# A change to a kernel

A Trainium2 kernel in raw Bass. Each change is traced through the code before it is run; then its result is given, and at the end why.

## The inputs

The reference program's inputs, by name, type and shape:

~~~text
x: float32 [4, 512, 256]
cond_256: float32 [4, 64]
L0_cond_Wqkv: float32 [768, 256]
L0_cond_bqkv: float32 [768]
L0_cond_Wout: float32 [256, 256]
L0_cond_bout: float32 [256]
L0_cond_Wc1: float32 [256, 320]
L0_cond_bc1: float32 [256]
L0_cond_Wc2: float32 [16, 256]
L0_cond_bc2: float32 [16]
L0_cond_We1: float32 [256, 64]
L0_cond_be1: float32 [256]
L0_cond_We2: float32 [256, 256]
L0_cond_be2: float32 [256]
L0_cond_ln_g: float32 [256]
L0_cond_ln_b: float32 [256]
L1_cond_q_right: float32 [4, 64]
L1_cond_spectral_gate: float32 [1, 1, 1, 64]
~~~

## The kernel

This version passes the check below.

~~~python
from contextlib import ExitStack
import concourse.bass as bass
from concourse import mybir
ALU = mybir.AluOpType
ACT = mybir.ActivationFunctionType
AX_X = mybir.AxisListType.X
F32 = mybir.dt.float32
F32R = mybir.dt.float32r
P = 128
B, S, E = 4, 512, 256
H, HD, CD = 16, 16, 64
KT = E // P
IT = S // P
HG = 4
G = H // HG
GF = HG * HD
VW = 32
FI = 0.3 * 0.7
COH_EPS = 1e-8
LN_EPS = 1e-5
SCALE = float(HD) ** -0.5
PER_BATCH = G * IT * 2
STEPS = B * PER_BATCH
LEAD = 12
TERMS = 3
ROWS = TERMS * HD
HALF_SLOTS = 3
JOB_STEPS = {"q0": -20, "k0": -18, "q1": -6, "k1": -4, "v0": -2, "v1": 4, "coh0": 6, "coh1": 10, "z": 11, "zt": 13,
             "max0": 9, "max1": 17, "max2": 25, "max3": 33, "field": 27,
             "tok0": 24, "tok1": 32, "tok2": 40, "tok3": 48, "back0": 34, "back1": 50, "out0": 52, "out1": 54}
FIRST_STEPS = {"dk1": 0, "q0": 1, "k0": 2, "q1": 3, "k1": 4, "v0": 5, "v1": 6, "cond": 7, "norms": 7, "fpre": 8,
               "max0": 9, "coh0": 10, "coh1": 11, "z": 13, "zt": 15, "fpair": 16, "flog": 18}
BEFORE = ["dq0", "dk0", "dq1"]
EARLY = 14
LATE = ("q0", "q1", "k0", "k1", "out0", "out1")
def jobs_by_step():
    table = {}
    for b in range(B):
        steps = {**JOB_STEPS, **(FIRST_STEPS if b == 0 else {})}
        for name, step in steps.items():
            table.setdefault(PER_BATCH * b + step, []).append((name, b))
    return table
JOBS = jobs_by_step()
LAST_STEP = max(JOBS)
ORDER = [(name, 0) for name in BEFORE] + [job for n in range(LAST_STEP + 1) for job in JOBS.get(n, [])]
PLACE = {job: n for n, job in enumerate(ORDER)}
def weigh_at(n):
    k, odd = divmod(n - LEAD - 3, 2)
    return k if not odd and 0 <= k < STEPS // 2 else None
def events():
    order = []
    for n in range(STEPS + LEAD):
        if n < STEPS:
            order.append(("S", n))
        if n >= LEAD:
            order.append(("T", n - LEAD))
    return order
EVENTS = events()
SLOT = {event: n % 2 if n < LEAD else (n - LEAD + 2) % 3 for n, event in enumerate(EVENTS)}
AHEAD = {event: next((e for e in reversed(EVENTS[:n]) if SLOT[e] == SLOT[event]), None)
         for n, event in enumerate(EVENTS)}
def before_in_bank(job):
    n = PLACE[job]
    if n < EARLY:
        return ORDER[n - 4] if n >= 4 else None
    return ORDER[n - 1] if n > EARLY else last_early(0)
def last_early(bank):
    return ORDER[max(n for n in range(EARLY) if n % 4 == bank)]
ROW_BV, ROW_BOUT, ROW_Q, ROW_GATE, ROW_END = 0, 256, 512, 1024, 1088
SMALL_BE2, SMALL_G, SMALL_B, SMALL_END = 0, 256, 512, 768
COL_BQK, COL_BC1, COL_BE1, COL_DIR, COL_BC2, COL_PART, COL_MASK, COL_END = 0, 4, 6, 8, 12, 13, 17, 19
W64_E1, W64_C1, W64_COND, W64_QR, W64_END = 0, 256, 512, 516, 520
LEFT = [[(1, 0), (-1, 1), (-1, 2), (-1, 3)], [(1, 1), (1, 0), (-1, 3), (1, 2)],
        [(1, 2), (1, 3), (1, 0), (-1, 1)], [(1, 3), (-1, 2), (1, 1), (1, 0)]]
RIGHT = [[(1, 0), (1, 1), (1, 2), (1, 3)], [(-1, 1), (1, 0), (-1, 3), (1, 2)],
         [(-1, 2), (1, 3), (1, 0), (-1, 1)], [(-1, 3), (-1, 2), (1, 1), (1, 0)]]
def wait(eng, sem, value):
    if value > 0:
        eng.wait_ge(sem, value)
def slot_of(half):
    return half % HALF_SLOTS, half // HALF_SLOTS
def build(nc, x, xT, wdirT, wqkvT, wc1T, wc2T, we2T, woutT, w64, rows, small, cols, pe_table, identity, out):
    with ExitStack() as ctx:
        def sb(name, shape, dt=F32):
            return ctx.enter_context(nc.sbuf_tensor(name, shape, dt))
        def sem(name):
            return ctx.enter_context(nc.semaphore(name))
        w_dir = sb("w_dir", [P, KT, 512])
        w_raw = sb("w_raw", [P, KT, 1024])
        w_hi = sb("w_hi", [P, KT, 1024], F32R)
        w_lo = sb("w_lo", [P, KT, 1024], F32R)
        we2 = sb("we2", [P, KT, E])
        wo = sb("wo", [P, KT, E])
        wf = sb("wf", [P, KT, E])
        wc2 = sb("wc2", [P, KT, VW])
        c64 = sb("c64", [CD, W64_END])
        row = sb("row", [P, ROW_END])
        srow = sb("srow", [B, SMALL_END])
        col = sb("col", [P, COL_END])
        nbc2 = sb("nbc2", [P, 1])
        pe_tab = sb("pe_tab", [P, S])
        ident = sb("ident", [P, P])
        x_tok = sb("x_tok", [P, IT, E])
        x_raw = sb("x_raw", [P, KT, S])
        x_hi = sb("x_hi", [P, 2, KT, S], F32R)
        x_lo = sb("x_lo", [P, 2, KT, S], F32R)
        qk_hi = sb("qk_hi", [P, 2, S], F32R)
        qk_lo = sb("qk_lo", [P, 2, S], F32R)
        dir_part = sb("dir_part", [P, 2, S], F32R)
        stack = sb("stack", [P, 2, HALF_SLOTS * 4, S], F32R)
        vals = sb("vals", [P, IT, H, VW])
        hT = sb("hT", [P, KT, S])
        ez = sb("ez", [P, P])
        coh = sb("coh", [P, 2, IT, H])
        maxima = sb("maxima", [P, 2, 2, 2, IT])
        max_rows = sb("max_rows", [16, P], F32R)
        probs = sb("probs", [P, 4, 2, S])
        v_new = sb("v_new", [P, IT, E])
        v_sum = sb("v_sum", [P, 2, E])
        bv4 = sb("bv4", [P, E])
        o_raw = sb("o_raw", [P, S])
        den = sb("den", [P, IT, HG])
        rden = sb("rden", [P, IT, HG])
        o_tok = sb("o_tok", [P, IT, E])
        oT = sb("oT", [P, KT, S])
        y = sb("y", [P, IT, E])
        q_all = sb("q_all", [P, 2, 2, 4, CD])
        q_ss = sb("q_ss", [P, 2, CD])
        n_sq = sb("n_sq", [CD, 2, 4])
        n_s2 = sb("n_s2", [CD, 2, 2])
        n_ss = sb("n_ss", [CD, 2])
        n_half = sb("n_half", [CD, 2])
        n_ones = sb("n_ones", [CD, P])
        n_diag = sb("n_diag", [CD, 2, CD])
        left = w_raw[:, 0, :].rearrange("p (k c d) -> p k c d", k=4, c=4)
        right = w_raw[:, 1, :].rearrange("p (k c d) -> p k c d", k=4, c=4)
        amap = sb("amap", [P, 4, 4, CD])
        prod = sb("prod", [P, 4, 4, CD])
        hE = sb("hE", [P, KT, B])
        percond = sb("percond", [P, KT, B])
        fld = sb("fld", [B, 3, E])
        fbn = sb("fbn", [B, 6])
        fstat = sb("fstat", [B, 8])
        fexp = sb("fexp", [B, S])
        fpair = sb("fpair", [B, P])
        fpairT = sb("fpairT", [P, B])
        fvec = sb("fvec", [P, KT])
        fa_now = sb("fa_now", [P, S])
        pair_ps = [ctx.enter_context(nc.psum_tensor(f"pair_ps{i}", [P, 2, S], F32)) for i in range(3)]
        o_ps = ctx.enter_context(nc.psum_tensor("o_ps", [P, S], F32))
        job_ps = ctx.enter_context(nc.psum_tensor("job_ps", [P, S], F32))
        scratch = nc.dram_tensor("qk_scratch", (2 * B, 4, P, S), F32, kind="Internal").ap()
        fa_rows = nc.dram_tensor("fa_rows", (B, S), F32, kind="Internal").ap()
        ld_dir, ld_col, ld_qk, ld_wv, ld_wc, ld_ident = map(
            sem, ("ld_dir", "ld_col", "ld_qk", "ld_wv", "ld_wc", "ld_ident"))
        ld_x, ld_w64, ld_row, ld_small, ld_we2, ld_wc2, ld_pe, ld_wo, ld_tok = map(
            sem, ("ld_x", "ld_w64", "ld_row", "ld_small", "ld_we2", "ld_wc2", "ld_pe", "ld_wo", "ld_tok"))
        ones_done, w_split = sem("ones_done"), sem("w_split")
        x_hi_done, x_lo_done = sem("x_hi_done"), sem("x_lo_done")
        job_filled = sem("job_filled")
        dir_hi_done, dir_lo_done = sem("dir_hi_done"), sem("dir_lo_done")
        q_hi_done, q_lo_done = sem("q_hi_done"), sem("q_lo_done")
        side_written = [sem(f"side_written{side}") for side in range(2)]
        stack_loaded = [sem(f"stack_loaded{n}") for n in range(HALF_SLOTS)]
        s_filled, s_reduced, t_filled, exp_done = sem("s_filled"), sem("s_reduced"), sem("t_filled"), sem("exp_done")
        max_rows_done, max_loaded = sem("max_rows_done"), sem("max_loaded")
        av_done, o_raw_done = sem("av_done"), sem("o_raw_done")
        v_new_done, v_ready, v_blank = sem("v_new_done"), sem("v_ready"), sem("v_blank")
        v_step, v_sum_done = sem("v_step"), sem("v_sum_done")
        h_ready, ez_done, coh_done = sem("h_ready"), sem("ez_done"), sem("coh_done")
        norm_step, fvec_done, oT_ready = sem("norm_step"), sem("fvec_done"), sem("oT_ready")
        y_done, out_ready, out_stored, last_filled = (
            sem("y_done"), sem("out_ready"), sem("out_stored"), sem("last_filled"))
        pool_step, diag_done, norms_done = sem("pool_step"), sem("diag_done"), sem("norms_done")
        cond_done, fpre_done, bn_step, fpair_done, fpairT_done = (
            sem("cond_done"), sem("fpre_done"), sem("bn_step"), sem("fpair_done"), sem("fpairT_done"))
        fmax_done, fexp_done, frec_done, fatt_done, fa_written, fa_loaded, wf_done = map(
            sem, ("fmax_done", "fexp_done", "frec_done", "fatt_done", "fa_written", "fa_loaded", "wf_done"))
        def read_out(job):
            name, b = job
            n = int(name[-1]) if name[-1].isdigit() else 0
            return {
                "dq": (dir_lo_done, 2 * n + 1), "dk": (dir_lo_done, 2 * n + 2),
                "q": (q_lo_done, 4 * b + 2 * n + 1), "k": (q_lo_done, 4 * b + 2 * n + 2),
                "v": (v_new_done, 2 * b + n + 1), "max": (max_rows_done, G * b + n + 1),
                "coh": (h_ready, KT * b + n + 1), "z": (ez_done, b + 1), "zt": (coh_done, b + 1),
                "field": (fvec_done, b + 1), "tok": (norm_step, 3 * (G * b + n) + 3),
                "back": (oT_ready, KT * b + n + 1), "out": (out_ready, 2 * b + n + 1),
                "cond": (cond_done, 4), "fpre": (fpre_done, 1), "norms": (norms_done, 1),
                "fpair": (fpairT_done, 1), "flog": (fexp_done, 1),
            }[name.rstrip("0123")]
        def wait_job(eng, job):
            wait(eng, job_filled, PLACE[job] + 1)
        def bank(job):
            n = PLACE[job] % 4 if PLACE[job] < EARLY else 0
            return (job_ps[:, :], o_ps[:, :], pair_ps[2][:, 0, :], pair_ps[2][:, 1, :])[n]
        block = ctx.enter_context(nc.Block())
        @block.sync
        def _(sp):
            dir_w = wdirT.rearrange("(k p) n -> p k n", p=P)
            qkv_w = wqkvT.rearrange("(k p) n -> p k n", p=P)
            sp.dma_start(w_dir[:, :, 0:256], dir_w[:, :, 0:256]).then_inc(ld_dir, 16)
            sp.dma_start(col[:, :], cols).then_inc(ld_col, 16)
            sp.dma_start(w_raw[:, :, 0:2 * E], qkv_w[:, :, 0:2 * E]).then_inc(ld_qk, 16)
            sp.wait_ge(ld_dir, 16)
            sp.dma_start(w_dir[:, :, 256:512], dir_w[:, :, 256:512]).then_inc(ld_dir, 16)
            sp.dma_start(w_raw[:, :, 2 * E:3 * E], qkv_w[:, :, 2 * E:3 * E]).then_inc(ld_wv, 16)
            sp.dma_start(w_raw[:, :, 3 * E:4 * E],
                         wc1T[0:E, :].rearrange("(k p) n -> p k n", p=P)).then_inc(ld_wc, 16)
            sp.dma_start(ident[:, :], identity).then_inc(ld_ident, 16)
            sp.dma_start(c64[:, :], w64).then_inc(ld_w64, 16)
            sp.dma_start(we2[:, :, :], we2T.rearrange("(k p) n -> p k n", p=P)).then_inc(ld_we2, 16)
            sp.dma_start(srow[:, :], small.to_broadcast([B, SMALL_END])).then_inc(ld_small, 16)
            sp.dma_start(row[:, :], rows.to_broadcast([P, ROW_END])).then_inc(ld_row, 16)
            sp.dma_start(pe_tab[:, :], pe_table).then_inc(ld_pe, 16)
            def load_x(b):
                wait(sp, x_lo_done, b)
                if b == 1:
                    wait_job(sp, ("dk1", 0))
                sp.dma_start(x_raw[:, :, :], xT.rearrange("(k p) (b s) -> b p k s", p=P, b=B)[b]).then_inc(ld_x, 16)
            def load_tokens(b):
                wait(sp, y_done, b)
                sp.dma_start(x_tok[:, :, :], x.rearrange("b (i p) e -> b p i e", p=P)[b]).then_inc(ld_tok, 16)
            def write_qk(half):
                dst = scratch[half].rearrange("n p s -> p n s")
                for side in range(2):
                    wait(sp, q_hi_done, 2 * half + side + 1)
                    sp.dma_start(dst[:, 1 + side], qk_hi[:, side].bitcast(F32)).then_inc(side_written[side], 16)
                    wait(sp, q_lo_done, 2 * half + side + 1)
                    sp.dma_start(dst[:, 3 * side], qk_lo[:, side].bitcast(F32)).then_inc(side_written[side], 16)
            def read_stack(half):
                slot, turn = slot_of(half)
                for side in range(2):
                    sp.wait_ge(side_written[side], 32 * (half + 1))
                wait(sp, max_loaded, 16 * max(2 * half - 2, half))
                wait(sp, t_filled, 16 * (half - HALF_SLOTS + 1))
                first = 2 if half == 0 else 0
                if half < HALF_SLOTS:
                    sp.wait_ge(ones_done, 1)
                src = scratch[half].rearrange("n (r a h) s -> a r n h s", r=HD, a=2)
                for a in range(2):
                    for t, (q_part, k_part) in enumerate(((1, 3), (1, 2), (0, 2))):
                        dst = stack[64 * a + t * HD:64 * a + (t + 1) * HD, :, 4 * slot + first:4 * slot + 4, :]
                        sp.dma_start(dst.bitcast(F32), src[a][:, q_part:k_part + 1:k_part - q_part, first:4, :]
                                     ).then_inc(stack_loaded[slot], 16)
            def load_field(b):
                wait(sp, oT_ready, KT * b)
                sp.wait_ge(fa_written, 16)
                sp.dma_start(fa_now[:, :], fa_rows[b:b + 1].to_broadcast([P, S])).then_inc(fa_loaded, 16)
            def store(b):
                for half in range(2):
                    sp.wait_ge(out_ready, 2 * b + half + 1)
                    sp.dma_start(out.rearrange("b (i p) e -> b p i e", p=P)[b][:, 2 * half:2 * half + 2, :],
                                 y[:, 2 * half:2 * half + 2, :]).then_inc(out_stored, 16)
            load_x(1)
            write_qk(0)
            read_stack(0)
            write_qk(1)
            read_stack(1)
            for b in range(B):
                if b + 1 < B:
                    write_qk(2 * b + 2)
                    read_stack(2 * b + 2)
                if b == 0:
                    load_tokens(0)
                    sp.dma_start(wo[:, :, :], woutT.rearrange("(k p) n -> p k n", p=P)).then_inc(ld_wo, 16)
                    sp.wait_ge(fatt_done, 1)
                    sp.dma_start(fa_rows, fexp[:, :]).then_inc(fa_written, 16)
                if b:
                    store(b - 1)
                load_field(b)
                if b + 2 < B:
                    load_x(b + 2)
                if b + 1 < B:
                    write_qk(2 * b + 3)
                    read_stack(2 * b + 3)
                    load_tokens(b + 1)
            store(B - 1)
            sp.wait_ge(out_stored, 32 * B)
        @block.gpsimd
        def _(pool):
            count = [0]
            def chain(ins):
                ins.then_inc(pool_step, 1)
                count[0] += 1
                pool.wait_ge(pool_step, count[0])
            def split_weights(n, c0, c1, loaded):
                pool.wait_ge(loaded, 16)
                nc.gpsimd.tensor_copy(w_hi[:, :, c0:c1], w_raw[:, :, c0:c1]).then_inc(w_split, 1)
                pool.wait_ge(w_split, 2 * n + 1)
                nc.gpsimd.tensor_tensor(w_lo[:, :, c0:c1], w_raw[:, :, c0:c1], w_hi[:, :, c0:c1].bitcast(F32),
                                        ALU.subtract).then_inc(w_split, 1)
            def x_low(b):
                pool.wait_ge(x_hi_done, b + 1)
                nc.gpsimd.tensor_tensor(x_lo[:, b % 2], x_raw[:, :, :], x_hi[:, b % 2].bitcast(F32),
                                        ALU.subtract).then_inc(x_lo_done, 1)
            def sum_values(b):
                pool.wait_ge(v_new_done, 2 * (b + 1))
                wait(pool, fvec_done, b)
                nc.gpsimd.tensor_tensor(v_sum[:, :, :], v_new[:, 0:2], v_new[:, 2:4], ALU.add).then_inc(v_step, 1)
                pool.wait_ge(v_step, 2 * b + 1)
                nc.gpsimd.tensor_tensor(v_sum[:, 0], v_sum[:, 0], v_sum[:, 1], ALU.add).then_inc(v_step, 1)
                pool.wait_ge(v_step, 2 * b + 2)
                nc.gpsimd.tensor_tensor(v_sum[:, 0], v_sum[:, 0], bv4[:, :], ALU.add).then_inc(v_sum_done, 1)
            def values(b, g):
                pool.wait_ge(v_new_done, 2 * (b + 1))
                wait(pool, av_done, IT * (G * (b - 1) + g + 1) if b else 0)
                src = v_new[:, :, g * GF:(g + 1) * GF].rearrange("p i (h d) -> p i h d", h=HG)
                bias = row[:, ROW_BV + g * GF:ROW_BV + (g + 1) * GF].rearrange("p (h d) -> p h d", h=HG)
                nc.gpsimd.tensor_tensor(vals[:, :, g * HG:(g + 1) * HG, 0:HD], src,
                                        bias.unsqueeze(1).to_broadcast([P, IT, HG, HD]), ALU.add).then_inc(v_ready, 1)
            chain(nc.gpsimd.memset(n_half[:, :], -0.5))
            chain(nc.gpsimd.memset(n_ones[:, :], 1.0))
            nc.gpsimd.memset(vals[:, :, :, :], 0.0).then_inc(v_blank, 1)
            pool.wait_ge(v_blank, 1)
            nc.gpsimd.memset(vals[:, :, :, HD:HD + 1], 1.0).then_inc(v_blank, 1)
            pool.wait_ge(v_blank, 2)
            split_weights(0, 0, 2 * E, ld_qk)
            split_weights(1, 2 * E, 3 * E, ld_wv)
            split_weights(2, 3 * E, 4 * E, ld_wc)
            pool.wait_ge(ld_w64, 16)
            q_T = c64[:, W64_COND:W64_END].rearrange("d (n c) -> d n c", n=2)
            chain(nc.gpsimd.tensor_tensor(n_sq[:, :, :], q_T, q_T, ALU.mult))
            chain(nc.gpsimd.tensor_tensor(n_s2[:, :, :], n_sq[:, :, 0:2], n_sq[:, :, 2:4], ALU.add))
            chain(nc.gpsimd.tensor_tensor(n_ss[:, :], n_s2[:, :, 0], n_s2[:, :, 1], ALU.add))
            chain(nc.gpsimd.tensor_scalar(n_ss[:, :], n_ss[:, :], 1e-8, None, ALU.add))
            chain(nc.gpsimd.tensor_tensor(n_ss[:, :], n_ss[:, :], n_half[:, :], ALU.pow))
            pool.wait_ge(ld_ident, 16)
            nc.gpsimd.tensor_tensor(n_diag[:, :, :], ident[0:CD, 0:CD].unsqueeze(1).to_broadcast([CD, 2, CD]),
                                    n_ss[:, :].unsqueeze(2).to_broadcast([CD, 2, CD]), ALU.mult).then_inc(diag_done, 1)
            pool.wait_ge(ld_col, 16)
            chain(nc.gpsimd.tensor_scalar(nbc2[:, :], col[:, COL_BC2:COL_BC2 + 1], -1.0, None, ALU.mult))
            pool.wait_ge(ld_row, 16)
            chain(nc.gpsimd.tensor_scalar(bv4[:, :], row[:, ROW_BV:ROW_BV + E], 4.0, None, ALU.mult))
            x_low(1)
            for g in range(G):
                values(0, g)
            sum_values(0)
            pool.wait_ge(bn_step, 2)
            chain(nc.gpsimd.tensor_scalar(fstat[:, 2:3], fstat[:, 1:2], LN_EPS, None, ALU.add))
            chain(nc.gpsimd.tensor_tensor(fstat[:, 4:5], fstat[:, 2:3], n_half[0:B, 0:1], ALU.pow))
            pool.wait_ge(fpre_done, 1)
            chain(nc.gpsimd.tensor_scalar(fld[:, 1, :], fld[:, 0, :], fstat[:, 0:1], fstat[:, 4:5],
                                          ALU.subtract, ALU.mult))
            chain(nc.gpsimd.tensor_tensor(fld[:, 2, :], fld[:, 1, :], srow[:, SMALL_G:SMALL_G + E], ALU.mult))
            chain(nc.gpsimd.tensor_tensor(fld[:, 1, :], fld[:, 2, :], srow[:, SMALL_B:SMALL_B + E], ALU.add))
            pairs = fld[:, 1, :].rearrange("b (n two) -> b n two", two=2)
            nc.gpsimd.tensor_tensor(fpair[:, :], pairs[:, :, 0], pairs[:, :, 1], ALU.add).then_inc(fpair_done, 1)
            q_in = row[:, ROW_Q:ROW_Q + 2 * E].rearrange("p (n c d) -> p n c d", n=2, c=4)
            pool.wait_ge(norms_done, 1)
            chain(nc.gpsimd.tensor_tensor(q_ss[:, 1, :], q_ss[:, 1, :], row[:, ROW_GATE:ROW_GATE + CD], ALU.mult))
            for n in range(2):
                chain(nc.gpsimd.tensor_tensor(q_all[:, 0, n, :, :], q_in[:, n],
                                              q_ss[:, n, :].unsqueeze(1).to_broadcast([P, 4, CD]), ALU.mult))
            chain(nc.gpsimd.tensor_scalar(q_all[:, 1, :, :, :], q_all[:, 0, :, :, :], -1.0, None, ALU.mult))
            pool.wait_ge(w_split, 6)
            for c in range(4):
                for k in range(4):
                    s, n = LEFT[c][k]
                    nc.gpsimd.tensor_copy(left[:, k, c, :], q_all[:, (1 - s) // 2, 0, n, :]).then_inc(pool_step, 1)
                    s, n = RIGHT[k][c]
                    nc.gpsimd.tensor_copy(right[:, k, c, :], q_all[:, (1 - s) // 2, 1, n, :]).then_inc(pool_step, 1)
                    count[0] += 2
            pool.wait_ge(frec_done, 1)
            nc.gpsimd.tensor_scalar(fexp[:, :], fexp[:, :], fstat[:, 7:8], FI, ALU.mult,
                                    ALU.mult).then_inc(fatt_done, 1)
            pool.wait_ge(pool_step, count[0])
            for k in range(4):
                dst = amap if k == 0 else prod
                chain(nc.gpsimd.tensor_tensor(
                    dst[:, :, :, :], left[:, k].unsqueeze(2).to_broadcast([P, 4, 4, CD]),
                    right[:, k].unsqueeze(1).to_broadcast([P, 4, 4, CD]), ALU.mult))
                if k:
                    chain(nc.gpsimd.tensor_tensor(amap[:, :, :, :], amap[:, :, :, :], prod[:, :, :, :], ALU.add))
            diagonal = amap[:, :, :, :].rearrange("p c k d -> p (c k) d")[:, 0:16:5, :]
            chain(nc.gpsimd.tensor_scalar(diagonal, diagonal, 1.0, None, ALU.add))
            def apply_map(dst, tmp, src, n):
                d4 = dst.rearrange("p i (c d) -> p i c d", c=4)
                t4 = tmp.rearrange("p i (c d) -> p i c d", c=4)
                s4 = src.rearrange("p i (c d) -> p i c d", c=4)
                for k in range(4):
                    yield (d4 if k == 0 else t4, amap[:, :, k].unsqueeze(1).to_broadcast([P, n, 4, CD]),
                           s4[:, :, k].unsqueeze(2).to_broadcast([P, n, 4, CD]))
            tmp = prod[:, :, :, :].rearrange("p a b d -> p a (b d)")
            pool.wait_ge(ld_wo, 16)
            for k, (dst, a, s) in enumerate(apply_map(wf[:, :, :], tmp[:, 0:KT], wo[:, :, :], KT)):
                chain(nc.gpsimd.tensor_tensor(dst, a, s, ALU.mult))
                if k in (1, 2):
                    chain(nc.gpsimd.tensor_tensor(wf[:, :, :], wf[:, :, :], tmp[:, 0:KT], ALU.add))
            nc.gpsimd.tensor_tensor(wf[:, :, :], wf[:, :, :], tmp[:, 0:KT], ALU.add).then_inc(wf_done, 1)
            pool.wait_ge(wf_done, 1)
            def y_map(b):
                pool.wait_ge(ld_tok, 16 * (b + 1))
                chain(nc.gpsimd.tensor_tensor(x_tok[:, :, :], x_tok[:, :, :],
                                              row[:, ROW_BOUT:ROW_BOUT + E].unsqueeze(1).to_broadcast([P, IT, E]),
                                              ALU.add))
                wait(pool, out_stored, 32 * b)
                for k, (dst, a, s) in enumerate(apply_map(y[:, :, :], tmp, x_tok[:, :, :], IT)):
                    chain(nc.gpsimd.tensor_tensor(dst, a, s, ALU.mult))
                    if k in (1, 2):
                        chain(nc.gpsimd.tensor_tensor(y[:, :, :], y[:, :, :], tmp, ALU.add))
                nc.gpsimd.tensor_tensor(y[:, :, :], y[:, :, :], tmp, ALU.add).then_inc(y_done, 1)
            y_map(0)
            for b in range(1, B):
                if b + 1 < B:
                    x_low(b + 1)
                for g in range(3):
                    values(b, g)
                sum_values(b)
                values(b, 3)
                y_map(b)
        @block.scalar
        def _(act):
            def exponentials(t):
                act.wait_ge(t_filled, t + 1)
                if t % 2 == 0:
                    wait(act, av_done, t // 2 - 1)
                ps = pair_ps[SLOT["T", t]]
                nc.scalar.activation(probs[:, t % 4, :, :], ps[:, :, :], ACT.Exp, scale=SCALE).then_inc(exp_done, 1)
            def x_high(b):
                act.wait_ge(ld_x, 16 * (b + 1))
                if b >= 2:
                    wait_job(act, ("coh1", b - 2))
                nc.scalar.activation(x_hi[:, b % 2], x_raw[:, :, :], ACT.Copy).then_inc(x_hi_done, 1)
            def direct_high(job):
                wait_job(act, job)
                side, pair = "qk".index(job[0][1]), int(job[0][2])
                m = COL_PART + 2 * pair + side
                wait(act, dir_lo_done, 2 * pair + side - 1)
                nc.scalar.activation(dir_part[:, side, :], bank(job), ACT.Identity, bias=col[:, m:m + 1],
                                     scale=col[:, COL_MASK + side:COL_MASK + side + 1]).then_inc(dir_hi_done, 1)
            def qk_high(job):
                name, b = job
                side, half = "qk".index(name[0]), int(name[1])
                wait_job(act, job)
                wait(act, side_written[side], 32 * (2 * b + half))
                m = COL_BQK + 2 * side + half
                nc.scalar.activation(qk_hi[:, side, :], bank(job), ACT.Identity,
                                     bias=col[:, m:m + 1]).then_inc(q_hi_done, 1)
            def values(job):
                name, b = job
                half = int(name[1])
                wait_job(act, job)
                wait(act, v_ready, G * b)
                wait(act, v_sum_done, b)
                nc.scalar.activation(v_new[:, 2 * half:2 * half + 2, :],
                                     bank(job).rearrange("p (i e) -> p i e", i=2), ACT.Copy).then_inc(v_new_done, 1)
            def max_row(job):
                name, b = job
                g = int(name[3])
                slot, _ = slot_of(2 * b + g // 2)
                wait_job(act, job)
                wait(act, max_loaded, 16 * (G * b + g))
                nc.scalar.activation(max_rows[:, :], bank(job)[0:16, 0:P], ACT.Copy).then_inc(max_rows_done, 1)
                act.wait_ge(max_rows_done, G * b + g + 1)
                first = 4 * slot + 2 * (g % 2)
                dst = stack[ROWS:64 + ROWS + 1:64, 0, first:first + 2, :].bitcast(F32)
                act.dma_start(dst.rearrange("a h (i p) -> a (h i) p", p=P),
                              max_rows[:, :].bitcast(F32)).then_inc(max_loaded, 16)
            def hidden(job):
                name, b = job
                blk = int(name[3])
                wait_job(act, job)
                if b:
                    wait_job(act, ("z", b - 1))
                nc.scalar.activation(hT[:, blk, :], bank(job), ACT.Tanh,
                                     bias=percond[:, blk, b:b + 1]).then_inc(h_ready, 1)
            def logit_exp(job):
                b = job[1]
                wait_job(act, job)
                if b:
                    wait_job(act, ("zt", b - 1))
                else:
                    act.wait_ge(pool_step, 8)
                nc.scalar.activation(ez[:, :], bank(job)[:, 0:P], ACT.Exp, scale=-1.0,
                                     bias=nbc2[:, 0:1]).then_inc(ez_done, 1)
            def attention_out(gg):
                act.wait_ge(av_done, IT * (gg + 1))
                if gg:
                    wait_job(act, (f"tok{(gg - 1) % G}", (gg - 1) // G))
                nc.scalar.activation(o_raw[:, :], o_ps[:, :], ACT.Copy).then_inc(o_raw_done, 1)
            def condition(job):
                wait_job(act, job)
                for blk in range(KT):
                    nc.scalar.activation(percond[:, blk, :], bank(job)[:, blk * B:(blk + 1) * B], ACT.Identity,
                                         bias=col[:, COL_BC1 + blk:COL_BC1 + blk + 1]).then_inc(cond_done, 1)
                    nc.scalar.activation(hE[:, blk, :], bank(job)[:, (KT + blk) * B:(KT + blk + 1) * B], ACT.Relu,
                                         bias=col[:, COL_BE1 + blk:COL_BE1 + blk + 1]).then_inc(cond_done, 1)
            def field_logits(job):
                wait_job(act, job)
                act.wait_ge(fmax_done, 1)
                nc.scalar.activation(fexp[:, :], bank(job)[0:B, :], ACT.Exp, bias=fstat[:, 5:6],
                                     accum_out=fstat[:, 6:7]).then_inc(fexp_done, 1)
            def evacuate(job):
                kind = job[0].rstrip("0123")
                if kind in ("dq", "dk"):
                    direct_high(job)
                elif kind in ("q", "k"):
                    qk_high(job)
                elif kind == "v":
                    values(job)
                elif kind == "max":
                    max_row(job)
                elif kind == "coh":
                    hidden(job)
                elif kind == "z":
                    logit_exp(job)
                elif kind == "cond":
                    condition(job)
                elif kind == "norms":
                    wait_job(act, job)
                    nc.scalar.activation(q_ss[:, :, :].rearrange("p n d -> p (n d)"), bank(job)[:, 0:P],
                                         ACT.Copy).then_inc(norms_done, 1)
                elif kind == "fpre":
                    wait_job(act, job)
                    act.wait_ge(bn_step, 1)
                    nc.scalar.activation(fld[:, 0, :], bank(job)[0:B, 0:E], ACT.Copy).then_inc(fpre_done, 1)
                elif kind == "fpair":
                    wait_job(act, job)
                    nc.scalar.activation(fpairT[:, :], bank(job)[:, 0:B], ACT.Copy).then_inc(fpairT_done, 1)
                elif kind == "flog":
                    field_logits(job)
            act.dma_start(x_raw[:, :, :], xT.rearrange("(k p) (b s) -> b p k s", p=P, b=B)[0]).then_inc(ld_x, 16)
            act.dma_start(wc2[:, :, :], wc2T.rearrange("(k p) n -> p k n", p=P)).then_inc(ld_wc2, 16)
            x_high(0)
            act.wait_ge(ld_col, 16)
            for name in BEFORE:
                direct_high((name, 0))
            for n in range(LAST_STEP + 1):
                if n % PER_BATCH == 4 and n // PER_BATCH < B - 1:
                    x_high(n // PER_BATCH + 1)
                if LEAD <= n < STEPS + LEAD:
                    exponentials(n - LEAD)
                k = weigh_at(n)
                if k is not None and k % IT == IT - 1:
                    attention_out(k // IT)
                for job in JOBS.get(n, []):
                    evacuate(job)
        @block.vector
        def _(dve):
            def reduce_scores(u):
                dve.wait_ge(s_filled, u + 1)
                gg, pair, i = u // 8, u % 8 // IT, u % IT
                if u % 8 == 0 and gg >= 2:
                    wait_job(dve, (f"max{(gg - 2) % G}", (gg - 2) // G))
                nc.vector.tensor_reduce(maxima[:, gg % 2, :, pair, i], pair_ps[SLOT["S", u]][:, :, :], AX_X,
                                        ALU.max, negate=True).then_inc(s_reduced, 1)
            def direct_low(job):
                side, pair = "qk".index(job[0][1]), int(job[0][2])
                dve.wait_ge(dir_hi_done, 2 * pair + side + 1)
                m = COL_DIR + 2 * pair + side
                nc.vector.scalar_tensor_tensor(out=stack[:, side, pair, :], in0=bank(job), scalar=col[:, m:m + 1],
                                               in1=dir_part[:, side, :].bitcast(F32), op0=ALU.add,
                                               op1=ALU.subtract).then_inc(dir_lo_done, 1)
            def qk_low(job):
                name, b = job
                side, half = "qk".index(name[0]), int(name[1])
                dve.wait_ge(q_hi_done, 4 * b + 2 * half + side + 1)
                m = COL_BQK + 2 * side + half
                nc.vector.scalar_tensor_tensor(out=qk_lo[:, side, :], in0=bank(job), scalar=col[:, m:m + 1],
                                               in1=qk_hi[:, side, :].bitcast(F32),
                                               op0=ALU.add, op1=ALU.subtract).then_inc(q_lo_done, 1)
            def coherence(job):
                b = job[1]
                wait_job(dve, job)
                nc.vector.tensor_scalar(coh[:, b % 2], bank(job)[:, 0:P].rearrange("p (i w) -> p i w", i=IT)[:, :, 0:H],
                                        COH_EPS / (1.0 - FI), (1.0 + COH_EPS) / (1.0 - FI),
                                        ALU.mult, ALU.add).then_inc(coh_done, 1)
            def normalise(job):
                name, b = job
                g = int(name[3])
                wait_job(dve, job)
                t4 = bank(job).rearrange("p (i h w) -> p i h w", i=IT, h=HG)
                dve.wait_ge(coh_done, b + 1)
                nc.vector.tensor_tensor(den[:, :, :], t4[:, :, :, HD],
                                        coh[:, b % 2, :, g * HG:(g + 1) * HG], ALU.mult).then_inc(norm_step, 1)
                dve.wait_ge(norm_step, 3 * (G * b + g) + 1)
                nc.vector.reciprocal(rden[:, :, :], den[:, :, :]).then_inc(norm_step, 1)
                dve.wait_ge(norm_step, 3 * (G * b + g) + 2)
                if b and g % 2 == 0:
                    wait_job(dve, (f"back{g // 2}", b - 1))
                nc.vector.tensor_tensor(
                    o_tok[:, :, g * GF:(g + 1) * GF].rearrange("p i (h d) -> p i h d", h=HG),
                    t4[:, :, :, 0:HD], rden[:, :, :].unsqueeze(3).to_broadcast([P, IT, HG, HD]),
                    ALU.mult).then_inc(norm_step, 1)
            def attention_back(job):
                name, b = job
                blk = int(name[4])
                wait_job(dve, job)
                dve.wait_ge(fvec_done, b + 1)
                dve.wait_ge(fa_loaded, 16 * (b + 1))
                if b:
                    wait_job(dve, ("out1", b - 1))
                nc.vector.scalar_tensor_tensor(out=oT[:, blk, :], in0=fa_now[:, :], scalar=fvec[:, blk:blk + 1],
                                               in1=bank(job), op0=ALU.mult, op1=ALU.add).then_inc(oT_ready, 1)
            def output(job):
                name, b = job
                half = int(name[3])
                if b == B - 1:
                    dve.wait_ge(last_filled, half + 1)
                    ps = pair_ps[0][:, half, :]
                else:
                    wait_job(dve, job)
                    ps = bank(job)
                dve.wait_ge(y_done, b + 1)
                nc.vector.tensor_tensor(
                    y[:, 2 * half:2 * half + 2, :], ps.rearrange("p (i e) -> p i e", i=2),
                    y[:, 2 * half:2 * half + 2, :], ALU.add).then_inc(out_ready, 1)
            def evacuate(job):
                kind = job[0].rstrip("0123")
                if kind in ("dq", "dk"):
                    direct_low(job)
                elif kind in ("q", "k"):
                    qk_low(job)
                elif kind == "zt":
                    coherence(job)
                elif kind == "tok":
                    normalise(job)
                elif kind == "back":
                    attention_back(job)
                elif kind == "out":
                    output(job)
                elif kind == "field":
                    wait_job(dve, job)
                    nc.vector.tensor_copy(fvec[:, :], bank(job)[:, 0:KT]).then_inc(fvec_done, 1)
                elif kind == "fpre":
                    wait_job(dve, job)
                    nc.vector.bn_stats(fbn[:, :], bank(job)[0:B, 0:E]).then_inc(bn_step, 1)
                    dve.wait_ge(bn_step, 1)
                    nc.vector.bn_aggr(fstat[:, 0:2], fbn[:, :]).then_inc(bn_step, 1)
                elif kind == "flog":
                    wait_job(dve, job)
                    nc.vector.tensor_reduce(fstat[:, 5:6], bank(job)[0:B, :], AX_X, ALU.max,
                                            negate=True).then_inc(fmax_done, 1)
                    dve.wait_ge(fexp_done, 1)
                    nc.vector.reciprocal(fstat[:, 7:8], fstat[:, 6:7]).then_inc(frec_done, 1)
            nc.vector.memset(stack[:, 1, 2:, :].bitcast(F32), 1.0).then_inc(ones_done, 1)
            dve.wait_ge(x_hi_done, 1)
            nc.vector.tensor_tensor(x_lo[:, 0], x_raw[:, :, :], x_hi[:, 0].bitcast(F32),
                                    ALU.subtract).then_inc(x_lo_done, 1)
            dve.wait_ge(ld_col, 16)
            for name in ("dq0", "dk0"):
                direct_low((name, 0))
            for n in range(LAST_STEP + 2):
                if n < STEPS:
                    reduce_scores(n)
                if n == 0:
                    direct_low(("dq1", 0))
                for job in JOBS.get(n - 1, []):
                    if job[0] in LATE:
                        evacuate(job)
                for job in JOBS.get(n, []):
                    if job[0] not in LATE:
                        evacuate(job)
        @block.tensor
        def _(pe):
            def claim(job):
                if before_in_bank(job):
                    wait(pe, *read_out(before_in_bank(job)))
            def split_product(out_ap, stat, mov):
                for n, (k, a, c) in enumerate(((0, 0, 0), (1, 0, 0), (0, 1, 0), (1, 1, 0), (0, 0, 1), (1, 0, 1))):
                    ins = nc.tensor.matmul(out_ap, stat(a, k), mov(c, k), start=(n == 0), stop=(n == 3 * KT - 1))
                return ins
            w = (w_hi, w_lo)
            xs = (x_hi, x_lo)
            def direct(job):
                claim(job)
                pair = int(job[0][2])
                c0 = 256 * pair + (P if job[0][1] == "k" else 0)
                pe.wait_ge(ld_dir, 16 * (pair + 1))
                for k in range(KT):
                    ins = nc.tensor.matmul(bank(job), w_dir[:, k, c0:c0 + P], x_raw[:, k, :],
                                           start=(k == 0), stop=(k == KT - 1))
                ins.then_inc(job_filled, 1)
            def project(job):
                claim(job)
                name, b = job
                kind, n = name[:-1], int(name[-1])
                pe.wait_ge(x_lo_done, b + 1)
                pe.wait_ge(w_split, {"q": 2, "k": 2, "v": 4, "coh": 6}[kind])
                if kind == "v":
                    for tile in range(2):
                        i = 2 * n + tile
                        ins = split_product(bank(job)[:, tile * E:(tile + 1) * E],
                                            lambda a, k: xs[a][:, b % 2, k, i * P:(i + 1) * P],
                                            lambda c, k: w[c][:, k, 2 * E:3 * E])
                else:
                    c0 = {"q": 0, "k": E, "coh": 3 * E}[kind] + n * P
                    ins = split_product(bank(job), lambda a, k: w[a][:, k, c0:c0 + P],
                                        lambda c, k: xs[c][:, b % 2, k, :])
                ins.then_inc(job_filled, 1)
            def logits(job):
                claim(job)
                b = job[1]
                pe.wait_ge(h_ready, KT * (b + 1))
                pe.wait_ge(ld_wc2, 16)
                for k in range(KT):
                    for i in range(IT):
                        ins = nc.tensor.matmul(bank(job)[i * VW:(i + 1) * VW, 0:P], wc2[:, k, :],
                                               hT[:, k, i * P:(i + 1) * P], start=(k == 0), stop=(k == KT - 1))
                ins.then_inc(job_filled, 1)
            def logits_back(job):
                claim(job)
                pe.wait_ge(ez_done, job[1] + 1)
                nc.tensor.transpose(bank(job)[:, 0:P], ez[:, :], ident[:, :]).then_inc(job_filled, 1)
            def maxima_rows(job):
                claim(job)
                gg = G * job[1] + int(job[0][3])
                pe.wait_ge(s_reduced, 8 * (gg + 1))
                pe.wait_ge(ld_ident, 16)
                nc.tensor.transpose(bank(job)[0:16, 0:P], maxima[:, gg % 2].rearrange("p a h i -> p (a h i)"),
                                    ident[:, :]).then_inc(job_filled, 1)
            def field_out(job):
                claim(job)
                pe.wait_ge(v_sum_done, job[1] + 1)
                for blk in range(KT):
                    ins = nc.tensor.matmul(bank(job)[:, blk:blk + 1], v_sum[:, 0, blk * P:(blk + 1) * P],
                                           vals[:, 0, 0, HD:HD + 1], start=True, stop=True)
                ins.then_inc(job_filled, 1)
            def by_tokens(job):
                claim(job)
                pe.wait_ge(o_raw_done, G * job[1] + int(job[0][3]) + 1)
                for i in range(IT):
                    ins = nc.tensor.transpose(bank(job)[:, i * P:(i + 1) * P], o_raw[:, i * P:(i + 1) * P], ident[:, :])
                ins.then_inc(job_filled, 1)
            def by_features(job):
                claim(job)
                blk = int(job[0][4])
                pe.wait_ge(norm_step, 3 * (G * job[1] + 2 * blk + 2))
                for i in range(IT):
                    ins = nc.tensor.transpose(bank(job)[:, i * P:(i + 1) * P], o_tok[:, i, blk * P:(blk + 1) * P],
                                              ident[:, :])
                ins.then_inc(job_filled, 1)
            def output(job):
                half, b = int(job[0][3]), job[1]
                pe.wait_ge(wf_done, 1)
                pe.wait_ge(oT_ready, KT * (b + 1))
                if b == B - 1:
                    ps, done = pair_ps[0][:, half, :], last_filled
                    pe.wait_ge(exp_done, STEPS)
                else:
                    claim(job)
                    ps, done = bank(job), job_filled
                for tile in range(2):
                    i = 2 * half + tile
                    for k in range(KT):
                        ins = nc.tensor.matmul(ps[:, tile * E:(tile + 1) * E], oT[:, k, i * P:(i + 1) * P], wf[:, k, :],
                                               start=(k == 0), stop=(k == KT - 1))
                ins.then_inc(done, 1)
            def condition(job):
                claim(job)
                pe.wait_ge(ld_w64, 16)
                for n, c0 in enumerate((W64_C1, W64_C1 + P, W64_E1, W64_E1 + P)):
                    ins = nc.tensor.matmul(bank(job)[:, n * B:(n + 1) * B], c64[:, c0:c0 + P],
                                           c64[:, W64_COND:W64_COND + B], start=True, stop=True)
                ins.then_inc(job_filled, 1)
            def field_pre(job):
                claim(job)
                pe.wait_ge(cond_done, 4)
                pe.wait_ge(ld_we2, 16)
                pe.wait_ge(ld_small, 16)
                for k in range(KT):
                    nc.tensor.matmul(bank(job)[0:B, 0:E], hE[:, k, :], we2[:, k, :], start=(k == 0), stop=False)
                pe.wait_ge(pool_step, 2)
                nc.tensor.matmul(bank(job)[0:B, 0:E], n_ones[0:1, 0:B], srow[0:1, SMALL_BE2:SMALL_BE2 + E],
                                 start=False, stop=True).then_inc(job_filled, 1)
            def run_job(job):
                kind = job[0].rstrip("0123")
                if kind in ("dq", "dk"):
                    direct(job)
                elif kind in ("q", "k", "v", "coh"):
                    project(job)
                elif kind == "z":
                    logits(job)
                elif kind == "zt":
                    logits_back(job)
                elif kind == "max":
                    maxima_rows(job)
                elif kind == "field":
                    field_out(job)
                elif kind == "tok":
                    by_tokens(job)
                elif kind == "back":
                    by_features(job)
                elif kind == "out":
                    output(job)
                elif kind == "cond":
                    condition(job)
                elif kind == "fpre":
                    field_pre(job)
                elif kind == "norms":
                    claim(job)
                    pe.wait_ge(diag_done, 1)
                    nc.tensor.matmul(bank(job)[:, 0:P], n_ones[:, :], n_diag[:, :, :], start=True,
                                     stop=True).then_inc(job_filled, 1)
                elif kind == "fpair":
                    claim(job)
                    pe.wait_ge(fpair_done, 1)
                    nc.tensor.transpose(bank(job)[:, 0:B], fpair[:, :], ident[0:B, 0:B]).then_inc(job_filled, 1)
                elif kind == "flog":
                    claim(job)
                    pe.wait_ge(fpairT_done, 1)
                    pe.wait_ge(ld_pe, 16)
                    nc.tensor.matmul(bank(job)[0:B, :], fpairT[:, :], pe_tab[:, :], start=True,
                                     stop=True).then_inc(job_filled, 1)
            def slot_free(event):
                if AHEAD[event]:
                    kind, n = AHEAD[event]
                    pe.wait_ge(s_reduced if kind == "S" else exp_done, n + 1)
                elif SLOT[event] == 2:
                    for n in (2, 3):
                        pe.wait_ge(*read_out(last_early(n)))
            def scores_for_max(u):
                gg, pair, i = u // 8, u % 8 // IT, u % IT
                slot, turn = slot_of(gg // 2)
                p = 4 * slot + 2 * (gg % 2) + pair
                if gg == 0:
                    if i == 0:
                        pe.wait_ge(dir_lo_done, 2 * (pair + 1))
                elif u % 16 == 0 or u == 8:
                    pe.wait_ge(stack_loaded[slot], 96 * (turn + 1))
                slot_free(("S", u))
                for a in range(2):
                    ins = nc.tensor.matmul(pair_ps[SLOT["S", u]][:, a, :],
                                           stack[64 * a:64 * a + ROWS, 0, p, i * P:(i + 1) * P],
                                           stack[64 * a:64 * a + ROWS, 1, p, :], start=True, stop=True)
                ins.then_inc(s_filled, 1)
            def scores(t):
                gg, j, pair = t // 8, t % 8 // 2, t % 2
                slot, _ = slot_of(gg // 2)
                p = 4 * slot + 2 * (gg % 2) + pair
                if t % 8 == 0:
                    pe.wait_ge(max_loaded, 16 * (gg + 1))
                slot_free(("T", t))
                for a in range(2):
                    ins = nc.tensor.matmul(pair_ps[SLOT["T", t]][:, a, :],
                                           stack[64 * a:64 * a + ROWS + 1, 1, p, j * P:(j + 1) * P],
                                           stack[64 * a:64 * a + ROWS + 1, 0, p, :], start=True, stop=True)
                ins.then_inc(t_filled, 1)
            def weigh_values(k):
                gg, j = k // IT, k % IT
                pe.wait_ge(exp_done, 2 * k + 2)
                if j == 0:
                    pe.wait_ge(v_ready, gg + 1)
                    if gg:
                        pe.wait_ge(o_raw_done, gg)
                    else:
                        pe.wait_ge(*read_out(last_early(1)))
                for h in range(HG):
                    ins = nc.tensor.matmul(o_ps[h * VW:(h + 1) * VW, :], vals[:, j, gg % G * HG + h, :],
                                           probs[:, (2 * k + h // 2) % 4, h % 2, :], start=(j == 0), stop=(j == IT - 1))
                ins.then_inc(av_done, 1)
            pe.wait_ge(ld_x, 16)
            for name in BEFORE:
                direct((name, 0))
            for n in range(LAST_STEP + 1):
                if n < STEPS:
                    scores_for_max(n)
                if LEAD <= n < STEPS + LEAD:
                    scores(n - LEAD)
                k = weigh_at(n)
                if k is not None:
                    weigh_values(k)
                for job in JOBS.get(n, []):
                    run_job(job)
def kernel(x, cond_256, L0_cond_Wqkv, L0_cond_bqkv, L0_cond_Wout, L0_cond_bout, L0_cond_Wc1, L0_cond_bc1,
           L0_cond_Wc2, L0_cond_bc2, L0_cond_We1, L0_cond_be1, L0_cond_We2, L0_cond_be2, L0_cond_ln_g,
           L0_cond_ln_b, L1_cond_q_right, L1_cond_spectral_gate):
    import numpy as np
    import concourse.bacc as bacc
    from concourse.bass_utils import run_bass_kernel_spmd
    f = lambda a: np.asarray(a)
    inv = np.float32(10000.0) ** (np.arange(0, E, 2, dtype=np.float32) / np.float32(E))
    table = np.sin(np.arange(S, dtype=np.float32)[None, :] / inv[:, None]).astype(np.float32)
    w64 = np.concatenate([f(L0_cond_We1).T, f(L0_cond_Wc1)[:, E:].T, f(cond_256).reshape(4, CD).T,
                          f(L1_cond_q_right).reshape(4, CD).T], axis=1)
    by_part = lambda a: a.reshape(4, 4, 2, HD, -1).transpose(0, 3, 2, 1, 4).reshape(2 * E, -1)
    def by_pair(a, spare):
        sides = a[:2 * E].reshape(2, H // 2, 2, HD, -1)
        out = np.zeros((2, 2, 2, 64, a.reshape(a.shape[0], -1).shape[1]), np.float32)
        for pair in range(2):
            for side in range(2):
                for t in range(TERMS):
                    out[pair, side, :, t * HD:(t + 1) * HD] = sides[side, pair]
                if side == 1:
                    out[pair, side, :, ROWS] = spare
        return out.reshape(4 * P, -1)
    low = np.zeros((2, 2, 64), np.float32)
    low[0, :, 2 * HD:3 * HD] = low[1, :, 0:HD] = 1.0
    low = low.reshape(2, P)
    wqkv, bqkv = f(L0_cond_Wqkv), f(L0_cond_bqkv)
    wdir, bdir = by_pair(wqkv, 0.0), by_pair(bqkv, 1.0)
    wqkv = np.concatenate([by_part(wqkv[:2 * E]), wqkv[2 * E:]])
    rows = np.concatenate([bqkv[2 * E:], f(L0_cond_bout), f(cond_256).ravel(), f(L1_cond_q_right).ravel(),
                           f(L1_cond_spectral_gate).ravel()])[None, :]
    small = np.concatenate([f(L0_cond_be2), f(L0_cond_ln_g), f(L0_cond_ln_b)])[None, :]
    wc2 = np.zeros((E, VW), np.float32)
    wc2[:, :H] = f(L0_cond_Wc2).T
    bc2 = np.zeros((IT, VW), np.float32)
    bc2[:, :H] = f(L0_cond_bc2)
    cols = np.concatenate([by_part(bqkv[:2 * E]).reshape(4, P), f(L0_cond_bc1).reshape(2, P),
                           f(L0_cond_be1).reshape(2, P), bdir.reshape(4, P), bc2.reshape(1, P),
                           np.where(low[[0, 1, 0, 1]] > 0, bdir.reshape(4, P), 0.0), low]).T
    arrays = {
        "x": f(x), "xT": f(x).reshape(B * S, E).T, "wdirT": wdir.T, "wqkvT": wqkv.T, "wc1T": f(L0_cond_Wc1).T,
        "wc2T": wc2, "we2T": f(L0_cond_We2).T, "woutT": f(L0_cond_Wout).T, "w64": w64,
        "rows": rows, "small": small, "cols": cols, "pe_table": table, "identity": np.eye(P, dtype=np.float32),
    }
    arrays = {name: np.ascontiguousarray(a) for name, a in arrays.items()}
    nc = bacc.Bacc("TRN2", target_bir_lowering=False, num_devices=1)
    aps = [nc.dram_tensor(name, a.shape, F32, kind="ExternalInput").ap() for name, a in arrays.items()]
    out = nc.dram_tensor("out", (B, S, E), F32, kind="ExternalOutput").ap()
    build(nc, *aps, out)
    return run_bass_kernel_spmd(nc, [arrays], core_ids=[0]).results[0]["out"]
~~~

## The check

Each version is built for the chip and then run in the instruction-level simulator with its race detector on. The run must end, and the outputs must be finite and agree with the reference within bounds. A version can fail by a data race, a semaphore race, a deadlock, NaN or inf, wrong values, a read of memory that it has not written, or a refusal by the build. The simulator fills memory that was never written with NaN and refuses most reads of bytes that still belong to an earlier tile. The race detector takes semaphore waits and drains, with what follows from them, as order. Queue order serves between TensorE's matmuls and transposes, except in the row-tile case below; on another engine it does not order a compute instruction's write after an earlier compute instruction's read, whatever the distance. It also counts as data races, when nothing orders them, two engines on one PSUM bank and 32-partition quadrant, reads included; two matmuls from different row tiles of one tiling mode into one bank and quadrant; and two Pool instructions in which different Q7 cores both read or both write the same 16 partitions, the cores being counted from each operand's start partition. A wait on an engine's compute instruction covers its earlier compute instructions. Most reads of SBUF or PSUM bytes last written under another tensor's name are refused, padding included.

## Change 1, to the kernel above

~~~diff
--- before.py
+++ after.py
@@ -232,7 +232,6 @@
                 slot, turn = slot_of(half)
                 for side in range(2):
                     sp.wait_ge(side_written[side], 32 * (half + 1))
-                wait(sp, max_loaded, 16 * max(2 * half - 2, half))
                 wait(sp, t_filled, 16 * (half - HALF_SLOTS + 1))
                 first = 2 if half == 0 else 0
                 if half < HALF_SLOTS:
@@ -241,6 +240,7 @@
                 for a in range(2):
                     for t, (q_part, k_part) in enumerate(((1, 3), (1, 2), (0, 2))):
                         dst = stack[64 * a + t * HD:64 * a + (t + 1) * HD, :, 4 * slot + first:4 * slot + 4, :]
+                        wait(sp, stack_loaded[slot], 16 * (6 * turn + 3 * a + t - 1) if 3 * a + t > 1 else 0)
                         sp.dma_start(dst.bitcast(F32), src[a][:, q_part:k_part + 1:k_part - q_part, first:4, :]
                                      ).then_inc(stack_loaded[slot], 16)
             def load_field(b):
~~~

### Trace

1. The diff, in order.
 - Hunk 1, `read_stack`: drops SP's `wait(sp, max_loaded, 16 * max(2 * half - 2, half))`. It touches semaphore `max_loaded` only.
 - Hunk 2, the six-DMA loop of `read_stack`: adds an SP wait on `stack_loaded[slot]` for `16 * (6 * turn + 3 * a + t - 1)` when `3 * a + t > 1`. No buffer, shape or destination changes.

2. Hunk 1, write against write. The `max_loaded` increments come from `max_row`, whose DMA writes `stack[ROWS:64 + ROWS + 1:64, 0, first:first + 2, :]`, which is partitions 48 and 112 of side 0. The DMAs of `read_stack` write `64 * a + t * HD` onwards, so partitions 0 to 47 and 64 to 111. Can the two kinds of write overlap without the wait? For a=0, t=2 the range is 32 to 47, and for a=1, t=2 it is 96 to 111. The byte sets are disjoint.

3. Hunk 1, write against read. Half 3 reuses slot 0, half 6 reuses it again, and half 7 reuses slot 1. The kept line `wait(sp, t_filled, 16 * (half - HALF_SLOTS + 1))` gives 16 for half 3, 64 for half 6 and 80 for half 7. T scores 0 to 15 read half 0, so a count of 16 means the last T read of slot 0 has finished. S scores of the same half stand earlier on the TensorE queue; step n issues S n and T n-12. The Trainium skill's TensorE page states that matmuls start and complete in program order, so the S reads are covered too. Old writers of slot 0, pairs 0 and 1, are `direct_low`; S reads them after `dir_lo_done`, and T follows S. That closes the reuse.

4. Hunk 1, first use. Halves 0, 1 and 2 write fresh slots over the memset of side 1, which `sp.wait_ge(ones_done, 1)` still covers. The DRAM sources are covered by `sp.wait_ge(side_written[side], 32 * (half + 1))`, the full count of two DMAs per half. Does `max_loaded` keep its one-at-a-time count? `max_row` waits `16 * (G * b + g)` before its own DMA, so the removal leaves that count exact.

5. Hunk 2, values. Let m = 3a + t. For half 0, turn 0: m=0 and m=1 issue with no wait. Before m=2 the wait is 16, before m=3 it is 32, before m=4 it is 48, before m=5 it is 64. For half 3, turn 1, the values are 112, 128, 144, 160. For half 7, slot 1, turn 2, they are 208, 224, 240, 256. Issued DMAs on that semaphore before each wait number 6·turn + m, giving 32 against a need of 16 at the first. Every wait can be met, so there is no hang here.

6. Hunk 2, which increments meet the wait? Before m=2 of half 0, DMAs m=0 and m=1 are both in flight and both carry `.then_inc(stack_loaded[slot], 16)`. A wait for 16 can be met by all of m=0, by all of m=1, or by a mixture. The Trainium skill's DMA page says each engine posts its own increment, that completion is not FIFO per issuing engine, and that two DMAs in flight sharing one semaphore can satisfy a wait before the first has landed. Both DMAs sit on SP, but queue placement does not make a count of 16 on their shared semaphore mean that the first has landed.

7. Does some other line order the pair? Between m=0 and m=1 the added expression yields 0, and `wait` skips values of 0. Before m=3, of three issued only two need be complete, and the same holds up to m=5, where 64 is awaited with 80 issued. So the ambiguity recurs in every half and slot.

8. Do other waits in the code have this form? `ld_dir` is raised to 16 before the second load is issued; `side_written` is awaited at its full 32 per half; TensorE awaits `stack_loaded[slot]` at 96·(turn+1), the sum of all issued. Those name complete sets. The new waits name a partial sum of increments in flight.

9. Does the ambiguity damage data? The later DMAs write partitions disjoint from the earlier ones, and TensorE still waits for the full 96. The values would stay right, so the fault lies in the semaphore alone, and the check counts a wait that different increments can meet.

10. Weighing. Hunk 1 closes by partition ranges and `t_filled`. Hunk 2 makes, from `read_stack(0)` on, a wait for 16 with two DMAs of 16 outstanding, on every schedule. The forecast is a semaphore race on `stack_loaded[0]`, first at m=2 of half 0; the remaining doubt is whether the detector reports a wait that guards no data.

Verdict before the run: it fails with a semaphore race (chance of passing: 14 in 100).

### Result

The version failed with a semaphore race.

~~~text
SemaphoreRace: SP (I-82) waits for semaphore $126 stack_loaded0 >= 16, which can be met by SP (I-79) (incremented it to 16) and also by SP (I-80) (incremented it to 32): on hardware the wait may pass after either.
~~~

## Trying a fix

Steps 6 and 7 found this: I-79 and I-80 are m=0 and m=1 of half 0, I-82 the added wait for 16. Each added wait must count every increment issued on its semaphore that is not ordered after the increments it counts. Waiting only before m=2 and m=4 does so and keeps the limit of two in flight.

~~~diff
--- before.py
+++ after.py
@@ -241,5 +241,5 @@
                     for t, (q_part, k_part) in enumerate(((1, 3), (1, 2), (0, 2))):
                         dst = stack[64 * a + t * HD:64 * a + (t + 1) * HD, :, 4 * slot + first:4 * slot + 4, :]
-                        wait(sp, stack_loaded[slot], 16 * (6 * turn + 3 * a + t - 1) if 3 * a + t > 1 else 0)
+                        wait(sp, stack_loaded[slot], 16 * (6 * turn + 3 * a + t) if 3 * a + t in (2, 4) else 0)
                         sp.dma_start(dst.bitcast(F32), src[a][:, q_part:k_part + 1:k_part - q_part, first:4, :]
                                      ).then_inc(stack_loaded[slot], 16)
~~~

The waits become 32 and 64 plus 96 per turn, exactly what has been issued on the slot's semaphore, so no other increments can meet them. Later increments follow the wait on SP. TensorE's 96 * (turn + 1) stays the full sum, and t_filled orders the next turn after it. The new risk is a fault hidden behind the first, from the dropped max_loaded wait; partition ranges and t_filled speak against it. Chance of passing: 91 in 100.

The patched version passed the check.

The run confirms that waits for the full issued sum clear the semaphore race, and that dropping the `max_loaded` wait passes beside the paced loads, though not tested alone; the patched version was not run on a chip. The patch cures the fault. It gives up some overlap: the third DMA can no longer be issued while one of the first two is outstanding, nor the fifth beside the third or fourth. No other printed wait needs mending.

## Why change 1 failed

The check's rule decides: among DMA increments on one semaphore, one that a wait does not count is safe only when ordered after the wait or after the increments it counts. The added wait left one uncounted that was neither.

Before the change `read_stack` had no wait on this semaphore. TensorE asked for `96 * (turn + 1)`, a whole sum, and `t_filled` held the next turn's DMAs behind that wait.

By the code a chip's values would not suffer; not run on a chip.

The trace in hindsight. Step 6 decided it, and step 7 rightly found no line that orders the pair. Recounted, these hold: waits of 16, 32, 48, 64 for half 0, 112 to 160 for half 3 and 208 to 256 for half 7, as do the `t_filled` values 16, 64 and 80.

The first result settles step 10's doubt: the detector reports a wait even where it guards no data. It stopped before it could test steps 2 to 4 on the dropped `max_loaded` wait. The patched version also leaves that wait out and passed, which agrees with those steps, though only together with the new pacing. Step 9's finding that the failing version's values would stay right was not run.

To carry over. When a wait is added between DMAs that share one semaphore, compare its value with the sum already issued: if it is smaller and the outstanding DMAs are unordered, different completions can meet it, even when they come from one issuing engine.
